# A change to a kernel

A Trainium2 kernel in raw Bass. Each change is traced through the code before it is run; then its result is given, and at the end why.

## The kernel

This version passes the check below. Parts that the changes do not touch are left out, as marked.

~~~python
import concourse.bass as bass
from concourse import mybir
from contextlib import ExitStack
from functools import partial
F32 = mybir.dt.float32
BF16 = mybir.dt.bfloat16
U8 = mybir.dt.uint8
U32 = mybir.dt.uint32
I32 = mybir.dt.int32
ALU = mybir.AluOpType
ACT = mybir.ActivationFunctionType
AX = mybir.AxisListType
P = 128
S = 2048
D = 256
DT = D // P
NT = S // P
# ... lines 18 to 20 left out
SH = 16
COLUMNS = 32
NSH = D // SH
GH = 4
NG = NSH // GH
QC = 512
NQ = S // QC
QT = QC // P
DFF = 1024
FT = DFF // P
E = 8
R = 16
EXPERT_TILES = 2 * NT + E - 1
NEG = -1.0e30
# ... lines 35 to 39 left out
BAND = 64
BAND_PARTS = ((0, P, 0), (P, 3 * P, 0), (3 * P, QC, P))
class Attention:
    def __init__(self, kind, keys, head_dim):
        self.kind, self.keys, self.head_dim = kind, keys, head_dim
        self.tiles = keys // P + (1 if kind == "band" else 0)
        self.halves = head_dim // SH
        self.heads = GH // self.halves
        self.units = self.heads // 2
        self.pairs = [len(self.key_tiles(c)) for c in range(NQ)]
        self.pairs_group = sum(self.pairs)
        self.jobs = [self.heads * QT * len(self.max_chunks(QT * c)) for c in range(NQ)]
        self.jobs_group = sum(self.jobs)
    def key_tiles(self, c):
        if self.kind == "band":
            return list(range(QT // 2))
        if self.kind == "causal":
            return list(range(min(self.tiles, QT * (c + 1))))
        return list(range(self.tiles))
    def first_query(self, c, kt):
        return max(kt - QT * c, 0) * P if self.kind == "causal" else 0
    def key_start(self, i):
        if self.kind == "band":
            return min(max(i * P - BAND, 0), self.keys - P)
        return i * P
    def max_chunks(self, t):
        if self.kind == "band":
            lo, hi = max(t * P - BAND, 0), min((t + 1) * P + BAND, S)
            return [(lo, hi - lo)]
        end = min(self.keys, (t + 1) * P) if self.kind == "causal" else self.keys
        return [(k, min(QC, end - k)) for k in range(0, end, QC)]
def clear_semaphores(nc, held):
    nc.clear_and_free_semaphores(held)
    held.clear()
    nc.all_engine_barrier()
def constants(sb):
    c = {"semaphores": []}
    c["ident"] = sb("ident", [P, P], F32)
# ... lines 78 to 86 stand in the diff
    with ExitStack() as ctx:
        user = ctx.enter_context(nc.sbuf_tensor("user_mask", [1, CTX], U8))
        rows = ctx.enter_context(nc.sbuf_tensor("mask_rows", [1, 3, S], BF16))
        ones = ctx.enter_context(nc.sbuf_tensor("ones_bf", [P, P], BF16))
        done, s_x, s_user, s_rows, s_store, s_ones, s_ones_set, s_zeros = (
            ctx.enter_context(nc.semaphore(n)) for n in ("const_done", "load_x", "load_mask", "mask_rows",
                                                         "store_masks", "ones", "ones_set", "zeros"))
        block = ctx.enter_context(nc.Block())
        @block.sync
        def _(sp):
            sp.dma_start(user[:, :], t["mask"]).then_inc(s_user, 16)
# ... lines 98 to 108 left out
        def _(dve):
# ... lines 110 to 113 left out
            dve.memset(rows[:, 1, CTX:S], NEG).then_inc(s_rows, 1)
            dve.memset(rows[:, 2, CTX:S], NEG).then_inc(s_rows, 1)
            dve.wait_ge(s_user, 16)
            dve.tensor_scalar(rows[:, 2, 0:CTX], user[:, :], 1.0, -NEG, ALU.subtract,
                              ALU.mult).then_inc(s_rows, 1)
        @block.gpsimd
        def _(pool):
            n = 0
            def fill(dst, value):
                nonlocal n
                pool.memset(dst, value).then_inc(done, 1)
                n += 1
                pool.wait_ge(done, n)
            def select(dst, op, fill_value, base, pattern, mult):
                nonlocal n
                pool.affine_select(out=dst, in_=dst, compare_op=op, fill=fill_value, base=base, pattern=pattern,
                                   channel_multiplier=mult).then_inc(done, 1)
                n += 1
                pool.wait_ge(done, n)
            fill(v_grp[:, :, :, :], 1.0)
            for eye in (c["ident"], c["ident_bf"]):
# ... lines 135 to 155 stand in the diff
class RowNorm:
    def __init__(self, nc, name, sb, pb, sem, x_tok, x_fm, cst, gain=None):
        self.x_tok, self.x_fm, self.cst, self.gain = x_tok, x_fm, cst, gain
        self.stat = sb("rn_stat", [P, NT, 6], F32)
        self.mean_var = sb("rn_mean_var", [P, NT, 2], F32)
        self.std = sb("rn_std", [P, NT], F32)
        self.inv = sb("rn_inv", [P, NT], F32)
        self.ps = [pb(f"rn_ps{i}", [P, QC], F32) for i in range(2)] if x_fm is not None else None
        self.s_stat, self.s_mv, self.s_std, self.s_inv, self.s_x, self.s_turn, self.s_fm = map(
            sem, ("rn_stat", "rn_mv", "rn_std", "rn_inv", "rn_x", "rn_turn", "rn_fm"))
        self.per_tile = 3 if gain is not None else 1
# ... lines 167 to 170 left out
    def root(self, act, quad):
        q = slice(quad * 4, quad * 4 + 4)
# ... lines 173 to 175 left out
    def scale(self, dve, quad):
        q = slice(quad * 4, quad * 4 + 4)
# ... lines 178 to 202 left out
def load_stacks(sp, at, g, slot, q_st, k_st, parts_q, parts_k, s_load):
    for n, (qp, kp) in enumerate(zip(Q_PARTS, K_PARTS)):
        rows = slice(n, ROWS_SPLIT, len(Q_PARTS))
        for st, parts, part, length in ((q_st, parts_q, qp, S), (k_st, parts_k, kp, at.keys)):
            src = parts[part, bass.ds(g * GH * SH, GH * SH), 0:length]
            sp.dma_start(st[rows, bass.ds(slot, 1), :, 0:length],
                         src.rearrange("(o j d) n -> d o j n", d=SH, o=1)).then_inc(s_load, 16)
LOADS = 2 * len(Q_PARTS)
class GroupAhead:
    def __init__(self, nc, at, name, maxima, stacks, parts, s_load, mask, cst):
        self.at, self.maxima, self.stacks, self.parts, self.s_load, self.mask = at, maxima, stacks, parts, s_load, mask
        self.window = MaxStream.windows(at)[0]
        self.count = len(self.window.entries)
        self.turn_at = {x: c for (_, c), x in self.window.turn_at.items()}
        self.s_mask = nc.alloc_semaphore(f"{name}_mask")
        cst["semaphores"].append(self.s_mask)
    def start(self, sp):
        for slot in range(2):
            for j in range(GH):
                sp.dma_start(self.stacks[1][ROW_MASK:ROW_MASK + 1, slot, j, 0:self.at.keys],
# ... lines 223 to 226 left out
    def send(self, sp, x, s_read):
        self.maxima.send(sp, self.maxima.s_early, 0, self.turn_at[x], s_read, x + 1)
    def finish(self, sp):
        sp.wait_ge(self.s_mask, 16 * 2 * GH)
    def product(self, pe, x, bank, s_product):
# ... lines 232 to 234 left out
        self.maxima.product(pe, 0, self.window.entries[x], bank, s_product)
    def reduce(self, dve, x, bank, s_read, count):
        self.maxima.reduce(dve, 0, self.window.entries[x], bank, s_read, count)
class StepAhead:
    def __init__(self, nc, name, plan, maxima, q_st, cst):
        self.plan, self.maxima, self.q_st = plan, maxima, q_st
        self.count = plan.ahead
        self.turn_at = {x: s for s, x in plan.turn_entry.items() if x < plan.ahead}
        self.s_ones = nc.alloc_semaphore(f"{name}_ones")
# ... lines 244 to 247 left out
    def load(self, sp, part):
        self.maxima.load(sp, part)
    def send(self, sp, x, s_read):
        self.maxima.send(sp, self.turn_at[x], s_read, x + 1)
    def finish(self, sp):
        sp.wait_ge(self.s_ones, 16)
    def product(self, pe, x, bank, s_product):
        self.maxima.product(pe, x, bank, s_product)
    def reduce(self, dve, x, bank, s_read, count):
        self.maxima.reduce(dve, x, bank, s_read, count)
def project(nc, at, name, x_fm, kv_fm, kv_source, w, bias, v_bias, value_rows, parts_q, parts_k, ahead, cst,
# ... lines 259 to 261 left out
    first = len(units) // DT
# ... lines 263 to 269 left out
    with ExitStack() as ctx:
        def sb(n, shape, dt):
            return ctx.enter_context(nc.sbuf_tensor(f"{name}_{n}", shape, dt))
        def sem(n):
            cst["semaphores"].append(nc.alloc_semaphore(f"{name}_{n}"))
            return cst["semaphores"][-1]
# ... lines 276 to 287 left out
        s_vmm, s_vout, s_clear = sem("vmm"), sem("vout"), sem("clear")
        s_store = [sem(f"store{i}") for i in range(NS)]
        s_wk, s_wv, s_kv, s_pad = sem("wk"), sem("wv"), sem("kv"), sem("pad")
        block = ctx.enter_context(nc.Block())
        @block.sync
        def _(sp):
# ... lines 294 to 301 left out
            for u, (side, m, k, n) in enumerate(units):
                for x in ahead.turn_at:
                    if x in entries_after(u):
                        ahead.send(sp, x, s_read)
# ... lines 306 to 317 left out
            for x in ahead.turn_at:
                if x >= entries_after(len(units) - 1).stop:
                    ahead.send(sp, x, s_read)
# ... lines 321 to 324 left out
        def _(pe):
            def entries(some):
                for x in some:
# ... lines 328 to 342 left out
            for u, (side, m, k, n) in enumerate(units):
                if u == S // QC:
                    pe.wait_ge(s_wk, 16)
                    if kv_source is not None:
                        pe.wait_ge(s_kv, 16)
                        pe.wait_ge(s_pad, 1)
# ... lines 349 to 374 left out
        def _(pool):
            if kv_source is not None:
                pool.memset(kv_fm[:, :, CTX:CTXP], 0.0).then_inc(s_pad, 1)
                pool.wait_ge(s_pad, 1)
            if clear_values is not None:
                pool.memset(clear_values, 1.0).then_inc(s_clear, 1)
# ... lines 381 to 386 left out
        def _(dve):
# ... lines 388 to 394 left out
            def entries(some):
                for x in some:
                    dve.wait_ge(s_product, x + 1)
                    ahead.reduce(dve, x, ps_m[x % 2], s_read, x + 1)
            def v_tiles():
                if clear_values is not None:
                    dve.wait_ge(s_clear, 1)
# ... lines 402 to 421 left out
class MaxStream:
    AHEAD = {"full": 84, "causal": 64, "band": 14}
    @staticmethod
    def sequence(at, groups):
        out, waiting = [], []
        for dg in range(groups):
            for c in range(NQ):
                jobs = [(h, a, i, k, n) for h in range(at.heads) for a in range(QT)
                        for i, (k, n) in enumerate(at.max_chunks(QT * c + a))]
                for job in jobs:
                    out.append(("max", dg, c) + job + (job is jobs[-1],))
# ... lines 433 to 435 left out
                waiting.append((("turn", dg, c), 4))
        return out + [w for w, _ in waiting]
    @classmethod
    def windows(cls, at):
        one, two = cls.sequence(at, 1), cls.sequence(at, 2)
        ahead = cls.AHEAD[at.kind]
        return cls(one[:ahead]), cls(two[ahead:ahead + len(one)]), cls(one[ahead:])
    def __init__(self, entries):
        self.entries = entries
        self.turn_at = {e[1:3]: x for x, e in enumerate(entries) if e[0] == "turn"}
    def spread(self, at):
        starts = {(0, c): sum(at.pairs[:c]) for c in range(NQ)}
        starts[(1, 0)] = at.pairs_group
        due = [(max(starts[step] - 1.5, 1), x + 1) for step, x in self.turn_at.items() if step in starts]
# ... lines 450 to 459 left out
        self.places, done = [], 0
        for k in range(at.pairs_group):
# ... lines 462 to 466 left out
            self.places.append(row)
class BankRing:
    def __init__(self, at, body, end, turn_at, banks):
        self.banks = banks
        self.order = []
        for g in range(NG):
            stream, k = body if g < NG - 1 else end, 0
            for c in range(NQ):
                for i in range(at.pairs[c]):
                    self.order += [("max", g, x) for place in stream.places[k] for x in place]
                    if i == turn_at and g * NQ + c > 0:
# ... lines 478 to 489 left out
class Maxima:
    def __init__(self, nc, at, name, sb, stacks, cst):
        self.at, self.cst = at, cst
        self.q_st, self.k_st = stacks
        self.columns = at.heads * QT
# ... lines 495 to 497 left out
        self.early = len(MaxStream.windows(at)[0].turn_at)
        self.s_found = nc.alloc_semaphore(f"{name}_neg")
        self.s_early = nc.alloc_semaphore(f"{name}_early")
        self.s_sent = nc.alloc_semaphore(f"{name}_negd")
        cst["semaphores"] += [self.s_found, self.s_early, self.s_sent]
    def sent(self, engine, n):
        if type(n) is int and n < self.early:
            engine.wait_ge(self.s_early, 16 * self.at.heads * (n + 1))
        else:
            engine.wait_ge(self.s_sent, 16 * self.at.heads * (n + 1 - self.early))
    def product(self, pe, g, entry, bank, s_product):
        at, q_st, k_st, cst = self.at, self.q_st, self.k_st, self.cst
        dg, c = entry[1:3]
        if entry[0] == "turn":
            pe.wait_ge(self.s_found, (g + dg) * NQ + c + 1)
            pe.transpose(bank[:, :].bitcast(BF16)[0:self.columns, 0:P], self.neg[:, :],
                         cst["ident_bf"][:, :]).then_inc(s_product, 1)
            return
        h, a, i, k, w, last = entry[3:]
        t, slot = QT * c + a, (g + dg) % 2
        out = bank[:, 0:w]
        masked = at.kind == "band" or (at.kind == "causal" and k + w == (t + 1) * P)
        for half in range(at.halves):
            rows = ROW_MASK + 1 if half == 0 else ROWS_SPLIT
            j = at.halves * h + half
            for q in range(0, P, COLUMNS):
                start = t * P + q
                mm = pe.matmul(out[q:q + COLUMNS, :], q_st[0:rows, slot, j, start:start + COLUMNS],
                               k_st[0:rows, slot, j, k:k + w], start=(half == 0),
                               stop=(half == at.halves - 1 and not masked), skip_group_check=True)
        if masked:
            if at.kind == "band":
                m, edge = cst["band_q"][:, k - t * P + BAND:k - t * P + BAND + w], out
            else:
                m, edge = cst["causal_q"][:, :], bank[:, w - P:w]
            for q in range(0, P, COLUMNS):
                mm = pe.matmul(edge[q:q + COLUMNS, :], cst["ident_bf"][:, q:q + COLUMNS], m, start=False, stop=True,
                               skip_group_check=True)
        mm.then_inc(s_product, 1)
    def reduce(self, dve, g, entry, bank, s_read, count):
        dg, c = entry[1:3]
        n = (g + dg) * NQ + c
# ... lines 540 to 544 left out
        h, a, i, k, w, last = entry[3:]
        dve.tensor_reduce(self.part[:, h * QT + a, i:i + 1], bank[:, 0:w], AX.X, ALU.max).then_inc(s_read, 1)
        if last:
# ... lines 548 to 551 left out
    def send(self, queue, s_sent, slot, c, s_read, count):
        queue.wait_ge(s_read, count)
        for h in range(self.at.heads):
            queue.dma_start(self.q_st[ROW_MAX:ROW_MAX + 1, bass.ds(slot, 1), self.at.halves * h,
                                   c * QC:(c + 1) * QC],
                         self.row[h * QT:(h + 1) * QT, :]).then_inc(s_sent, 16)
def attend(nc, at, name, v_tok, parts_q, parts_k, o_tok, stacks, maxima, s_load, closing, cst, behind):
    scale = float(at.head_dim) ** -0.5
    HEADS, UNITS, HALVES = at.heads, at.units, at.halves
# ... lines 561 to 563 left out
    V_FIRST = 6 if at.kind == "band" else 2
    TURN_AT = 1 if at.kind == "band" else 2
    body.spread(at)
    end.spread(at)
    with ExitStack() as ctx:
        def sb(n, shape, dt):
            return ctx.enter_context(nc.sbuf_tensor(f"{name}_{n}", shape, dt))
        def pb(n, shape, dt):
            return ctx.enter_context(nc.psum_tensor(f"{name}_{n}", shape, dt))
        def sem(n):
            cst["semaphores"].append(nc.alloc_semaphore(f"{name}_{n}"))
            return cst["semaphores"][-1]
        inv_den = sb("inv_den", [P, QT, GH, 1], F32)
        o_raw = sb("o_raw", [P, QC], F32)
        prob = sb("prob", [P, 2, HEADS, QC], F32)
        ps_s = [pb(f"ps_s{i}", [P, 2, QC], F32) for i in range(2)]
# ... lines 580 to 585 stand in the diff
        s_msc = sem("msc")
        s_mred = sem("mred")
        s_ocopy = sem("ocopy")
        s_turn = sem("turn")
        s_inv = sem("inv")
        s_norm = sem("norm")
        block = ctx.enter_context(nc.Block())
        def pairs_before(g, c):
            return g * at.pairs_group + sum(at.pairs[:c])
        def entries_before(g):
            return g * total
        def slot(g):
            return g % 2
        @block.sync
        def _(sp):
            load_closing(sp, *closing)
            with sp.Fori(0, NG - 1) as g:
                sp.wait_ge(s_load, 16 * LOADS * (g + 1))
                sp.wait_ge(s_pv, 2 + pairs_before(g, 0))
                load_stacks(sp, at, g + 1, slot(g + 1), q_st, k_st, parts_q, parts_k, s_load)
            sp.wait_ge(s_pv, 2 + pairs_before(NG, 0))
            behind(sp)
        @block.gpsimd
        def _(pool):
            pool.sem_inc(s_prob, 2)
            pool.sem_inc(s_pv, 2)
            pool.sem_inc(s_ocopy, 1)
            pool.sem_inc(s_turn, 1)
            def group(g, stream):
                pool.wait_ge(s_pv, 2 + pairs_before(g, 0))
                for some in (slice(0, V_FIRST), slice(V_FIRST, at.tiles)):
# ... lines 617 to 624 stand in the diff
        def _(pe):
            def scores(g, c, k, kt, u, un, between):
                bank = ps_s[k % 2 if UNITS == 1 else u]
                pe.wait_ge(s_prob, un + 1)
                for hh in range(2):
# ... lines 630 to 639 stand in the diff
                                rows = ROW_MAX + 1 if half == 0 else ROWS_SPLIT
                                j = HALVES * h + half
                                for q in range(0, P, COLUMNS):
# ... lines 643 to 649 stand in the diff
                            key = kt * P + q
                            mm = pe.matmul(bank[q:q + COLUMNS, hh, q0:QC],
# ... lines 652 to 661 stand in the diff
            def times_v(g, c, i, k, kt):
                if i == 0:
                    pe.wait_ge(s_ocopy, g * NQ + c + 1)
                    if c == 0:
                        pe.wait_ge(s_vgrp, 2 * g + 1)
# ... lines 667 to 672 stand in the diff
                    for part, (lo, hi, q0) in enumerate(BAND_PARTS):
                        a = 2 * kt * P + q0
                        for j in range(GH):
                            mm = pe.matmul(ps_o[32 * j:32 * j + 32, a:a + hi - lo], v_grp[:, t + part, j, :],
                                           prob[:, k % 2, j // HALVES, lo:hi], start=(i == 0 and part == 0),
                                           stop=(i == n - 1), skip_group_check=True)
                else:
                    q0 = at.first_query(c, kt)
                    for j in range(GH):
                        mm = pe.matmul(ps_o[32 * j:32 * j + 32, q0:QC], v_grp[:, kt, j, :],
                                       prob[:, k % 2, j, q0:QC],
                                       start=(i == 0), stop=(i == n - 1), skip_group_check=True)
                mm.then_inc(s_pv, 1)
            def bank_free(step):
# ... lines 687 to 691 left out
                else:
                    pe.wait_ge(s_mred, entries_before(user[1]) + user[2] + 1)
# ... lines 694 to 701 left out
            def group(g, stream, before):
                k = 0
                for c in range(NQ):
                    n = g * NQ + c
                    maxima.sent(pe, n)
                    for i, kt in enumerate(at.key_tiles(c)):
                        places = [partial(entries, g, stream, place) for place in stream.places[k]]
                        for u in range(UNITS):
                            scores(g, c, k, kt, u, UNITS * (pairs_before(g, 0) + k) + u, places[u])
                        if UNITS == 1:
                            places[1]()
                        places[2]()
                        if before is not None:
                            times_v(*before)
                        places[3]()
                        if i == TURN_AT and n > 0:
                            turn_out(n - 1)
                        before = (g, c, i, k, kt)
                        k += 1
                return before
            def entries(g, stream, place):
                for x in place:
                    stream_entry(g, stream, x)
            def stream_entry(g, stream, x):
                ahead = [i for i, e in enumerate(stream.entries) if e[1] == 1]
# ... lines 727 to 730 left out
                maxima.product(pe, g, stream.entries[x], ring.bank(step), s_msc)
# ... lines 732 to 737 left out
        def _(act):
            def copy_o(g, c):
                n = g * NQ + c
                act.wait_ge(s_pv, 2 + pairs_before(g, c + 1))
                act.wait_ge(s_turn, n + 1)
                act.activation(o_raw[:, :], ps_o[:, :], ACT.Copy).then_inc(s_ocopy, 1)
            def group(g, first=False):
                k = 0
                for c in range(NQ):
                    for i in range(at.pairs[c]):
                        pair = pairs_before(g, 0) + k
                        act.wait_ge(s_pv, pair + (2 if k == 0 and at.pairs_group % 2 else 1))
                        for u in range(UNITS):
                            un = UNITS * pair + u
                            act.wait_ge(s_scores, un + 1)
                            bank = ps_s[k % 2 if UNITS == 1 else u]
                            q0 = at.first_query(c, at.key_tiles(c)[i])
                            act.activation(prob[:, k % 2, 2 * u:2 * u + 2, q0:QC], bank[:, :, q0:QC], ACT.Exp,
                                           scale=scale).then_inc(s_prob, 1)
# ... lines 757 to 759 left out
            act.wait_ge(s_prob, 2)
# ... lines 761 to 767 left out
        def _(dve):
            def normalise(g, c, like):
# ... lines 770 to 772 left out
                heads = bank[:, :].rearrange("p (a j d) -> p a j d", a=QT, j=GH)
# ... lines 774 to 776 left out
                dve.reciprocal(inv_den[:, :, :, :], heads[:, :, :, SH:SH + 1]).then_inc(s_inv, 1)
                dve.wait_ge(s_inv, n + 1)
                dve.tensor_tensor(o_tok[:, cc * QT:(cc + 1) * QT, bass.ds(gg * GH * SH, GH * SH)]
                                  .rearrange("p a (j d) -> p a j d", d=SH), heads[:, :, :, 0:SH],
                                  inv_den[:, :, :, :].to_broadcast((P, QT, GH, SH)), ALU.mult).then_inc(s_norm, 1)
            def group(g, stream, like):
                k = 0
                for c in range(NQ):
                    for i in range(at.pairs[c]):
                        for place in stream.places[k]:
                            for x in place:
                                count = entries_before(g) + x + 1
                                dve.wait_ge(s_msc, count)
                                maxima.reduce(dve, g, stream.entries[x], ring.bank(("max", like, x)), s_mred, count)
# ... lines 791 to 808 left out
def close_attention(nc, name, x_tok, dst, x_fm, o_tok, closing, keep, cst):
    with ExitStack() as ctx:
        def sb(n, shape, dt):
            return ctx.enter_context(nc.sbuf_tensor(f"{name}_{n}", shape, dt))
        def pb(n, shape, dt):
            return ctx.enter_context(nc.psum_tensor(f"{name}_{n}", shape, dt))
        def sem(n):
            cst["semaphores"].append(nc.alloc_semaphore(f"{name}_{n}"))
            return cst["semaphores"][-1]
# ... lines 818 to 821 left out
        s_turn, s_fm, s_mm, s_base, s_y = map(sem, ("turn", "fm", "mm", "base", "y"))
        norm = RowNorm(nc, name, sb, pb, sem, dst, x_fm, cst, gain)
        LAG = 7
        block = ctx.enter_context(nc.Block())
# ... lines 826 to 895 left out
        self.at, self.name, self.keep, self.mask = at, name, keep, mask
        self.parts_q, self.parts_k, self.values = parts_q, parts_k, values
class Plan:
    LEAD = 5
    TURN_AT = 2
    def __init__(self, segments):
        self.segments = segments
        self.steps = [(si, c, g) for si in range(len(segments)) for c in range(NQ) for g in range(NG)]
        self.pairs, self.first = [], []
        for s, (si, c, g) in enumerate(self.steps):
            self.first.append(len(self.pairs))
            self.pairs += [(s, i, kt) for i, kt in enumerate(segments[si].at.key_tiles(c))]
# ... lines 908 to 916 left out
    def place_entries(self):
        placed, waiting = [], []
        for s, (si, c, g) in enumerate(self.steps):
# ... lines 920 to 923 left out
            weight, all_weight = 0, sum(j[4] + 60 for j in jobs)
# ... lines 925 to 935 left out
        self.places = [[[] for _ in range(4)] for _ in range(self.total)]
# ... lines 937 to 990 left out
class StepMaxima:
    def __init__(self, nc, plan, name, sb, q_st, k_st, masks, cst):
        self.plan, self.cst, self.masks = plan, cst, masks
# ... lines 994 to 999 left out
        self.s_sent = nc.alloc_semaphore(f"{name}_negd")
        self.s_load = [nc.alloc_semaphore(f"{name}_load{i}") for i in range(3)]
        cst["semaphores"] += [self.s_found, self.s_sent] + self.s_load
# ... lines 1003 to 1007 left out
    def load(self, sp, s):
        si, c, g = self.plan.steps[s]
        seg = self.plan.segments[si]
        heads = slice(g * GH * SH, (g + 1) * GH * SH)
# ... lines 1012 to 1026 left out
    def product(self, pe, x, bank, s_product):
        entry = self.plan.entries[x]
        if entry[0] == "turn":
            pe.wait_ge(self.s_found, entry[1] + 1)
            pe.transpose(bank[:, :].bitcast(BF16)[0:GH * QT, 0:P], self.neg[:, :],
                         self.cst["ident_bf"][:, :]).then_inc(s_product, 1)
            return
        s, h, a, i, k, w, last = entry[1:]
# ... lines 1035 to 1040 left out
    def reduce(self, dve, x, bank, s_read, count):
        entry = self.plan.entries[x]
        if entry[0] == "turn":
            if entry[1] > 0:
                dve.wait_ge(self.s_sent, 16 * entry[1])
            dve.tensor_copy(self.row[:, :], bank[:, :].bitcast(BF16)[0:GH * QT, 0:P]).then_inc(s_read, 1)
            return
        s, h, a, i, k, w, last = entry[1:]
# ... lines 1049 to 1054 left out
    def send(self, sp, s, s_read, count):
        sp.wait_ge(s_read, count)
        start = (s % 4) * GH * QC
        sp.dma_start(self.queries[ROW_MAX:ROW_MAX + 1, start:start + GH * QC],
                     self.row[:, :]).then_inc(self.s_sent, 16)
# ... lines 1060 to 1066 left out
def decoder_attention(nc, name, plan, maxima, q_st, x_tok, x_fm, ctx_fm, t, cst):
# ... lines 1068 to 1070 left out
    last = len(plan.steps) - 1
    with ExitStack() as ctx:
        def sb(n, shape, dt):
            return ctx.enter_context(nc.sbuf_tensor(f"{name}_{n}", shape, dt))
        def sem(n):
            cst["semaphores"].append(nc.alloc_semaphore(f"{name}_{n}"))
            return cst["semaphores"][-1]
        inv_den = sb("inv_den", [P, QT, GH, 1], F32)
        o_raw = sb("o_raw", [P, QC], F32)
        prob = sb("prob", [P, 2, GH, QC], F32)
# ... lines 1081 to 1098 left out
        s_scores, s_prob, s_pv, s_msc, s_mred, s_ocopy, s_turn, s_inv_den, s_norm = map(
            sem, ("scores", "prob", "pv", "msc", "mred", "ocopy", "turn", "inv_den", "norm"))
        s_oturn, s_ofm, s_prod, s_base, s_y, s_stat, s_mv, s_std, s_inv, s_x, s_xturn, s_xfm = map(
            sem, ("oturn", "ofm", "prod", "base", "y", "stat", "mv", "std", "inv", "x", "xturn", "xfm"))
        s_w, s_ctx, s_wo, s_pad, s_ones, s_mm, s_exact, s_high, s_rest, s_mid, s_low, s_vmm, s_vout = map(
            sem, ("w", "ctx", "wo", "pad", "ones", "mm", "exact", "high", "rest", "mid", "low", "vmm", "vout"))
        s_store = [sem(f"store{i}") for i in range(2)]
        block = ctx.enter_context(nc.Block())
# ... lines 1107 to 1154 left out
        def _(pe):
            def bank_free(step):
# ... lines 1157 to 1159 left out
                kind = user[0]
                if kind == "max":
                    pe.wait_ge(s_mred, user[1] - plan.ahead + 1)
# ... lines 1163 to 1178 left out
            def scores(p, h):
                s, i, kt = plan.pairs[p]
                n = GH * p + h
                if n >= len(ps_s):
                    pe.wait_ge(s_prob, n - len(ps_s) + 1)
# ... lines 1184 to 1188 left out
            def times_v(p):
                s, i, kt = plan.pairs[p]
# ... lines 1191 to 1195 left out
                pe.wait_ge(s_prob, GH * (p + 1))
# ... lines 1197 to 1217 left out
            def out_product(step):
# ... lines 1219 to 1224 left out
                for m in range(DT):
                    for q in range(0, P, COLUMNS):
                        mm = pe.matmul(plan.bank(step)[q:q + COLUMNS, 0:D], o_fm[:, n % 2, m, q:q + COLUMNS],
                                       wo_sb[:, plan.chunks[k][0], m, :], start=(m == 0), stop=(m == DT - 1),
                                       skip_group_check=True)
# ... lines 1230 to 1238 left out
            def unit_product(step):
                side, m, k, n = plan.unit_list[step[1]]
                if step[1] == 0:
                    pe.wait_ge(s_w, 80)
                    pe.wait_ge(s_ctx, 16)
                    pe.wait_ge(s_pad, 1)
# ... lines 1245 to 1264 left out
            for p in range(plan.total + 32):
                if p < plan.total:
                    if plan.pairs[p][1] == 0:
                        maxima.loaded(pe, step_of(p))
                        pe.wait_ge(maxima.s_sent, 16 * (step_of(p) + 1))
# ... lines 1270 to 1295 left out
        def _(act):
# ... lines 1297 to 1301 left out
            def exponentials(p):
                for h in range(GH):
# ... lines 1304 to 1307 left out
                    act.activation(prob[:, p % 2, h, :], ps_s[n % len(ps_s)][:, :], ACT.Exp,
                                   scale=scale).then_inc(s_prob, 1)
# ... lines 1310 to 1357 left out
        def _(pool):
            bases = 0
            def base(si, n):
# ... lines 1361 to 1368 left out
            pool.memset(ctx_sb[:, :, CTX:CTXP], 0.0).then_inc(s_pad, 1)
# ... lines 1370 to 1387 left out
        def _(dve):
# ... lines 1389 to 1395 left out
            def normalise(s):
                si, c, g = plan.steps[s]
                k = s // NG
                heads = plan.bank(("out", s))[:, :].rearrange("p (a j d) -> p a j d", a=QT, j=GH)
# ... lines 1400 to 1404 left out
                dve.reciprocal(inv_den[:, :, :, :], heads[:, :, :, SH:SH + 1]).then_inc(s_inv_den, 1)
# ... lines 1406 to 1469 left out
def gelu_ffn(nc, name, x_tok, z_tok, x_fm, w1, b1, w2, b2, cst):
    with ExitStack() as ctx:
        def sb(n, shape, dt):
            return ctx.enter_context(nc.sbuf_tensor(f"{name}_{n}", shape, dt))
        def pb(n, shape, dt):
            return ctx.enter_context(nc.psum_tensor(f"{name}_{n}", shape, dt))
        def sem(n):
            cst["semaphores"].append(nc.alloc_semaphore(f"{name}_{n}"))
            return cst["semaphores"][-1]
# ... lines 1479 to 1485 left out
        s_w, s_w2, s_up, s_h, s_dn, s_y, s_base = map(sem, ("w", "w2", "up", "h", "dn", "y", "base"))
        norm = RowNorm(nc, name, sb, pb, sem, x_tok, x_fm, cst)
        block = ctx.enter_context(nc.Block())
# ... lines 1489 to 1563 left out
def route(nc, name, x_fm, gate_w, gate_b, cols, gates, top, sums, spread, cst, load_more=lambda sp: None):
    lora = cols > E
    with ExitStack() as ctx:
        def sb(n, shape, dt):
            return ctx.enter_context(nc.sbuf_tensor(f"{name}_{n}", shape, dt))
        def sem(n):
            cst["semaphores"].append(nc.alloc_semaphore(f"{name}_{n}"))
            return cst["semaphores"][-1]
# ... lines 1572 to 1586 left out
        block = ctx.enter_context(nc.Block())
# ... lines 1588 to 1666 left out
def lora_ffn(nc, name, x_tok, x_fm, gates, top, sums, spread, wi, bi, wo, bo, lora_b, cst):
    with ExitStack() as ctx:
        def sb(n, shape, dt):
            return ctx.enter_context(nc.sbuf_tensor(f"{name}_{n}", shape, dt))
        def sem(n):
            cst["semaphores"].append(nc.alloc_semaphore(f"{name}_{n}"))
            return cst["semaphores"][-1]
# ... lines 1674 to 1688 left out
        block = ctx.enter_context(nc.Block())
        UNITS = NQ * FT
# ... lines 1691 to 1698 left out
        def _(pe):
# ... lines 1700 to 1708 left out
            def second(u):
                c, f = divmod(u, FT)
                pe.wait_ge(s_h1, u + 1)
                pe.matmul(ps_h[u % 4][:, :], lb_sb[:, f * P:(f + 1) * P], spread[:, 1, c * QC:(c + 1) * QC],
                          start=False, stop=True, skip_group_check=True).then_inc(s_two, 1)
# ... lines 1714 to 1795 left out
def place_tokens(nc, name, x_tok, gates, slots, tile_expert, x_slots, s_zero, s_scatter, cst, load_more):
    C = 2 * NT
    with ExitStack() as ctx:
        def sb(n, shape, dt):
            return ctx.enter_context(nc.sbuf_tensor(f"{name}_{n}", shape, dt))
        def sem(n):
            cst["semaphores"].append(nc.alloc_semaphore(f"{name}_{n}"))
            return cst["semaphores"][-1]
        before = sb("before", [P, P], F32)
# ... lines 1805 to 1812 left out
        base = sb("base", [P, E], F32)
# ... lines 1814 to 1820 left out
        block = ctx.enter_context(nc.Block())
# ... lines 1822 to 1878 left out
        def _(pool):
# ... lines 1880 to 1883 left out
            pool.affine_select(out=before[:, :], in_=before[:, :], compare_op=ALU.is_ge, fill=0.0, base=-1,
                               pattern=[[1, P]], channel_multiplier=-1).then_inc(s_const, 1)
# ... lines 1886 to 1900 left out
def expert_ffn(nc, name, x_tok, top, slots, tile_expert, x_slots, y_slots, weights, s_expert, s_biases, s_scatter, out,
# ... lines 1902 to 1906 left out
    with ExitStack() as ctx:
        def sb(n, shape, dt):
            return ctx.enter_context(nc.sbuf_tensor(f"{name}_{n}", shape, dt))
        def sem(n):
            cst["semaphores"].append(nc.alloc_semaphore(f"{name}_{n}"))
            return cst["semaphores"][-1]
# ... lines 1913 to 1934 left out
        s_part, s_first, s_sum, s_out = map(sem, ("part", "first", "sum", "out"))
        s_two = [sem(f"two{i}") for i in range(DEPTH)]
        norm = RowNorm(nc, name, sb, None, sem, x_tok, None, cst)
        block = ctx.enter_context(nc.Block())
# ... lines 1939 to 1965 left out
        def _(pe):
# ... lines 1967 to 1985 left out
            def turn_h(i, first=False):
                for hh in range(HALF):
                    pe.wait_ge(s_hrow, HALF * i + hh + 1)
                    if not first:
                        pe.wait_ge(s_hcol, FT * i + FH * hh - FH)
# ... lines 1991 to 2057 left out
        def _(dve):
# ... lines 2059 to 2064 left out
            def copy_h(i, first=False):
                for hh in range(HALF):
                    dve.wait_ge(s_up, HALF * i + hh + 1)
                    if not first:
                        dve.wait_ge(s_hturn, HALF * i + hh - 1)
                    dve.tensor_copy(h_rows[:, hh, :], ps_h[hh][:, :]).then_inc(s_hrow, 1)
# ... lines 2071 to 2096 left out
def decoder_kernel(nc, t, out):
    nc.disable_value_cache = True
    with ExitStack() as ctx:
        def sb(name, shape, dt, c=ctx):
            return c.enter_context(nc.sbuf_tensor(name, shape, dt))
# ... lines 2102 to 2105 left out
        masks = nc.dram_tensor("key_masks", (3, S), BF16).ap()
# ... lines 2107 to 2111 left out
        cst = constants(sb)
# ... lines 2113 to 2118 left out
        def attention(at, name, kv_source, mask, keep, dst, gamma=None, beta=None, behind=lambda sp: None):
            with ExitStack() as c:
# ... lines 2121 to 2124 left out
                maxima = Maxima(nc, at, name, lambda n, shape, dt: sb(n, shape, dt, c), (q_st, k_st), cst)
# ... lines 2126 to 2162 left out
        with ExitStack() as c:
# ... lines 2164 to 2170 left out
            maxima = StepMaxima(nc, plan, "d1", lambda n, shape, dt: sb(n, shape, dt, c), q_st, k_st, masks, cst)
# ... lines 2172 to 2246 left out
~~~

## The check

Each version is built for the chip and then run in the instruction-level simulator with its race detector on. The run must end, and the outputs must be finite and agree with the reference within bounds. A version can fail by a data race, a semaphore race, a deadlock, NaN or inf, wrong values, a read of memory that it has not written, or a refusal by the build. The simulator fills memory that was never written with NaN and refuses most reads of bytes that still belong to an earlier tile. The race detector takes semaphore waits and drains, with what follows from them, as order. Queue order serves between TensorE's matmuls and transposes, except in the row-tile case below; on another engine it does not order a compute instruction's write after an earlier compute instruction's read, whatever the distance. It also counts as data races, when nothing orders them, two engines on one PSUM bank and 32-partition quadrant, reads included; two matmuls from different row tiles of one tiling mode into one bank and quadrant; and two Pool instructions in which different Q7 cores both read or both write the same 16 partitions, the cores being counted from each operand's start partition. A wait on an engine's compute instruction covers its earlier compute instructions. Most reads of SBUF or PSUM bytes last written under another tensor's name are refused, padding included.

## Change 1, to the kernel above

~~~diff
--- before.py
+++ after.py
@@ -78,9 +78,7 @@
     c["ident_bf"] = sb("ident_bf", [P, P], BF16)
     c["eps"] = sb("eps", [P, 1], F32)
     c["zeros"] = sb("zeros", [P, D], F32)
-    c["causal_k"] = sb("causal_k", [P, P], BF16)
     c["causal_q"] = sb("causal_q", [P, P], BF16)
-    c["band_k"] = sb("band_k", [P, 3, QC], BF16)
     c["band_q"] = sb("band_q", [P, 2 * P], BF16)
     return c
 def prepare(nc, t, c, x_tok, x_fm, masks, q_st, k_st, v_grp):
@@ -135,21 +133,8 @@
                 fill(eye[:, :], 0.0)
                 select(eye[:, :], ALU.not_equal, 1.0, 0, [[-1, P]], 1)
             fill(c["eps"][:, :], EPS)
-            fill(c["causal_k"][:, :], 0.0)
-            select(c["causal_k"][:, :], ALU.is_ge, NEG, 0, [[1, P]], -1)
             fill(c["causal_q"][:, :], 0.0)
             select(c["causal_q"][:, :], ALU.is_ge, NEG, 0, [[-1, P]], 1)
-            fill(c["band_k"][:, :, :], 0.0)
-            fill(c["band_k"][BAND:P, 1, 0:P], NEG)
-            fill(c["band_k"][0:BAND, 2, 3 * P:QC], NEG)
-            for v in range(3):
-                for b in range(4):
-                    block = c["band_k"][:, v, b * P:(b + 1) * P]
-                    shift = BAND if (v, b) in ((1, 0), (2, 3)) else 0
-                    if b % 2 == 0:
-                        select(block, ALU.is_ge, NEG, shift, [[-1, P]], 1)
-                    else:
-                        select(block, ALU.is_ge, NEG, shift, [[1, P]], -1)
             fill(c["band_q"][:, :], 0.0)
             select(c["band_q"][:, :], ALU.is_ge, NEG, 0, [[1, 2 * P]], -1)
             select(c["band_q"][:, :], ALU.is_ge, NEG, 2 * BAND, [[-1, 2 * P]], 1)
@@ -580,6 +565,10 @@
         ring = BankRing(at, body, end, TURN_AT, [pb(f"ps_m{i}", [P, QC], F32) for i in range(3)])
         ps_o = pb("ps_o", [P, QC], F32)
         s_scores = sem("scores")
+        s_clear, s_pad = sem("clear"), sem("pad")
+        cleared = [{"band": 2 + (c == 0 and kt == 0) + (QT * c + 2 * kt + 2 == NT),
+                    "causal": UNITS if kt >= QT * c else 0}[at.kind]
+                   for c in range(NQ) for kt in at.key_tiles(c)]
         s_prob = sem("prob")
         s_pv = sem("pv")
         s_vgrp = sem("vgrp")
@@ -617,8 +606,51 @@
                     pool.tensor_copy(v_grp[:, some, :, 0:SH],
                                      v_tok[:, some, bass.ds(g * GH * SH, GH * SH)]
                                      .rearrange("p t (j d) -> p t j d", d=SH)).then_inc(s_vgrp, 1)
-                for (dg, c), x in stream.turn_at.items():
-                    maxima.send(pool, maxima.s_sent, slot(g + dg), c, s_mred, entries_before(g) + x + 1)
+                k = 0
+                for c in range(NQ):
+                    for kt in at.key_tiles(c):
+                        if at.kind == "band":
+                            clear_outside_band(g, k, QT * c + 2 * kt)
+                        elif kt >= QT * c:
+                            clear_ahead_of_query(g, k, at.first_query(c, kt))
+                        for step, x in stream.turn_at.items():
+                            if any(x in place for place in stream.places[k]):
+                                send(g, step, x)
+                        k += 1
+            def send(g, step, x):
+                maxima.send(pool, maxima.s_sent, slot(g + step[0]), step[1], s_mred, entries_before(g) + x + 1)
+            def clear_ahead_of_query(g, k, q0):
+                for u in range(UNITS):
+                    pool.wait_ge(s_prob, 2 + UNITS * (pairs_before(g, 0) + k) + u + 1)
+                    edge = prob[:, k % 2, 2 * u:2 * u + 2, q0:q0 + P]
+                    pool.affine_select(out=edge, in_=edge, compare_op=ALU.is_ge, fill=0.0, base=0,
+                                       pattern=[[0, 2], [1, P]], channel_multiplier=-1).then_inc(s_clear, 1)
+            def clear_outside_band(g, k, t):
+                pool.wait_ge(s_prob, 2 + pairs_before(g, 0) + k + 1)
+                heads = prob[:, k % 2, :, :].rearrange("p h (b n) -> p h b n", b=4)
+                first, last = t == 0, t + 2 == NT
+                some, fits = slice(2 if first else 0, 3, 2), 1 if first else 2
+                pool.affine_select(out=heads[:, :, some, :], in_=heads[:, :, some, :], compare_op=ALU.is_ge,
+                                   fill=0.0, base=0, pattern=[[0, HEADS], [0, fits], [-1, P]],
+                                   channel_multiplier=1).then_inc(s_clear, 1)
+                some, fits = slice(1, 2 if last else 4, 2), 1 if last else 2
+                pool.affine_select(out=heads[:, :, some, :], in_=heads[:, :, some, :], compare_op=ALU.is_ge,
+                                   fill=0.0, base=0, pattern=[[0, HEADS], [0, fits], [1, P]],
+                                   channel_multiplier=-1).then_inc(s_clear, 1)
+                if first:
+                    pool.memset(heads[BAND:P, :, 0, :], 0.0).then_inc(s_pad, 1)
+                    pool.wait_ge(s_pad, pads(g, k) + 1)
+                    pool.affine_select(out=heads[:, :, 0, :], in_=heads[:, :, 0, :], compare_op=ALU.is_ge, fill=0.0,
+                                       base=BAND, pattern=[[0, HEADS], [-1, P]],
+                                       channel_multiplier=1).then_inc(s_clear, 1)
+                if last:
+                    pool.memset(heads[0:BAND, :, 3, :], 0.0).then_inc(s_pad, 1)
+                    pool.wait_ge(s_pad, pads(g, k) + 1)
+                    pool.affine_select(out=heads[:, :, 3, :], in_=heads[:, :, 3, :], compare_op=ALU.is_ge, fill=0.0,
+                                       base=BAND, pattern=[[0, HEADS], [1, P]],
+                                       channel_multiplier=-1).then_inc(s_clear, 1)
+            def pads(g, k):
+                return 2 * g + (0 if k == 0 else 1)
             for g in range(NG):
                 group(g, body if g < NG - 1 else end)
         @block.tensor
@@ -630,10 +662,6 @@
                     h = 2 * u + hh
                     if at.kind == "band":
                         t = QT * c + 2 * kt
-                        edge = 1 if t == 0 else 2 if t + 2 == NT else 0
-                        for q in range(0, P, COLUMNS):
-                            pe.matmul(bank[q:q + COLUMNS, hh, :], cst["ident_bf"][:, q:q + COLUMNS],
-                                      cst["band_k"][:, edge, :], start=True, stop=True, skip_group_check=True)
                         for n, (lo, hi, q0) in enumerate(BAND_PARTS):
                             key, qs = at.key_start(t + n), t * P + q0
                             for half in range(HALVES):
@@ -643,7 +671,8 @@
                                     mm = pe.matmul(bank[q:q + COLUMNS, hh, lo:hi],
                                                    k_st[0:rows, bass.ds(slot(g), 1), j, key + q:key + q + COLUMNS],
                                                    q_st[0:rows, bass.ds(slot(g), 1), j, qs:qs + hi - lo],
-                                                   start=False, stop=True, skip_group_check=True)
+                                                   start=(half == 0), stop=(half == HALVES - 1),
+                                                   skip_group_check=True)
                     else:
                         q0 = at.first_query(c, kt)
                         for q in range(0, P, COLUMNS):
@@ -652,10 +681,6 @@
                                            k_st[0:ROW_MAX + 1, bass.ds(slot(g), 1), h, key:key + COLUMNS],
                                            q_st[0:ROW_MAX + 1, bass.ds(slot(g), 1), h, c * QC + q0:(c + 1) * QC],
                                            start=True, stop=True, skip_group_check=True)
-                        if at.kind == "causal" and kt >= QT * c:
-                            for q in range(0, P, COLUMNS):
-                                mm = pe.matmul(bank[q:q + COLUMNS, hh, q0:q0 + P], cst["ident_bf"][:, q:q + COLUMNS],
-                                               cst["causal_k"][:, :], start=False, stop=True, skip_group_check=True)
                     if hh == 0:
                         between()
                 mm.then_inc(s_scores, 1)
@@ -667,6 +692,8 @@
                 if c == (1 if at.kind == "band" else 0) and i == (0 if at.kind == "band" else V_FIRST):
                     pe.wait_ge(s_vgrp, 2 * g + 2)
                 pe.wait_ge(s_prob, 2 + UNITS * (pairs_before(g, 0) + k + 1))
+                if cleared[k]:
+                    pe.wait_ge(s_clear, g * sum(cleared) + sum(cleared[:k + 1]))
                 n = at.pairs[c]
                 if at.kind == "band":
                     t = QT * c + 2 * kt
~~~

### Trace

1. The diff, hunk by hunk.
- Hunk 1 removes the SBUF constants `causal_k` and `band_k`.
- Hunk 2 removes their Pool fills and selects in `prepare`; the counter `n` on `done` runs shorter.
- Hunk 3 adds semaphores `s_clear`, `s_pad` and the list `cleared`, one entry per pair of a group.
- Hunk 4 moves `maxima.send` into a per-pair loop on Pool and adds `affine_select` and `memset` on `prob`.
- Hunk 5 removes the `band_k` matmuls into `ps_s`, which carried `start=True`.
- Hunk 6 changes the band score matmuls to `start=(half == 0), stop=(half == HALVES - 1)`.
- Hunk 7 removes the `causal_k` matmuls.
- Hunk 8 adds `pe.wait_ge(s_clear, ...)` in `times_v`.

2. Removed blocks. Each `fill` and `select` waits on its own count `n`, so these waits shrink together. Any other engine's wait on `done` is left out. The removed matmuls carried no wait. In the causal case `mm.then_inc(s_scores, 1)` now attaches to the last score matmul, and the Trainium skill, "TensorE: Matmul & The Clock Gate", states that matmuls complete in program order. No printed line still names the removed constants.

3. The dictionary in `cleared`. Its keys are "band" and "causal" only, so kind "full" would raise at build. The lines that call `attend` are left out; `decoder_attention` is a separate routine. Not decidable here.

4. Accumulation flags, band. The loop order is part `n`, then `half`, then `q`. Part 0 writes columns 0:128 with start on half 0 and adds half 1; then part 1 writes 128:384, then part 2 writes 384:512. The Trainium skill, "PSUM — Partial Sum Buffer", states that a start clears bits, not data, over the bank and the written quadrants. Part 1's start comes after part 0 is complete, so no open group loses its bits. Each `q` is its own quadrant, and `hh` selects its own 2 KiB bank. The three parts cover 0:512, so the Exp reads only freshly written columns.

5. Counts on `s_clear`, band. `key_tiles` gives kt 0, 1; eight pairs per group; t = 0, 2, ..., 14. `cleared` = [3,2,2,2,2,2,2,3], sum 18. Pool increments: k=0 two selects plus the `first` one, 3; k=3 gives 2; k=7 (t+2 = 16) gives 3. PE waits 3 at g=0, k=0; 9 at k=3; 18 at k=7; 21 at g=1, k=0. One engine increments, and each wait equals the full count up to pair k. `s_pad`: `pads(0,0)+1` = 1, `pads(0,7)+1` = 2, `pads(1,0)+1` = 3, one increment each. These agree.

6. Counts, causal. Pairs are 4, 8, 12, 16 when keys cover S, 40 per group. Cleared pairs have kt ≥ 4c: k = 0..3, 8..11, 20..23, 36..39, each with UNITS increments. Pool waits `s_prob` ≥ 2 + UNITS·pair + u + 1. `s_prob` starts at 2 and the Exp of unit un brings it to un + 3, which is that value. The band wait 2 + pair + 1 matches when UNITS = 1, which the `ps_s[k % 2 if UNITS == 1 ...]` choice and `j // HALVES` suit; the head size is left out.

7. Ordering on `prob`. Exp write, then Pool select through `s_prob`, then PE read through `s_clear`. Within a group, the next Exp into slot k % 2 is pair p+2, which waits `s_pv` ≥ p + 3, the increment of `times_v(p)`, which itself waited on `s_clear`. The chain is closed. The next Pool access to that slot waits on that Exp, so Pool against Pool across pairs is ordered too.

8. Neighbouring Pool instructions within one pair. The first select covers blocks 0 and 2, the second 1 and 3: disjoint bytes, both starting at partition 0, so each core keeps its partitions. At `first`, `memset(heads[BAND:P, :, 0, :])` starts at partition 64, so cores counted from 64 write partitions 64..127. The preceding selects there touch blocks 2, 1, 3 (`slice(2, 3, 2)`, `slice(1, 4, 2)`), with no wait between them and the memset. Does the different-core rule bite? The bytes are disjoint. The check words the rule as the same 16 partitions written by different cores; whether it needs common bytes, the Trainium skill does not say, its warning concerns reading what another core wrote. That read is the following select on block 0, held by `pool.wait_ge(s_pad, pads(g, k) + 1)`, which also covers the two earlier selects. At `last` the memset starts at partition 0, and the selects touch blocks 0, 2 and 1. This leaves a residual risk at k=0 only.

9. Shapes. With t middle, `heads[:, :, 0:3:2, :]` is [128, HEADS, 2, 128] against pattern counts HEADS, 2, 128. At `first` the count is 1 and `fits` is 1. Operands are SBUF float32, legal for Pool.

10. Mask values. The predicates equal the removed ones: even blocks p − n ≥ 0, odd blocks n − p ≥ 0, base 64 on blocks (first, 0) and (last, 3), with partitions 64:128 and 0:64 zeroed. Causal: n − p ≥ 0 on columns q0:q0+128 for two heads. The fill is 0.0, which is what exp of NEG gave. The denominator comes from the ones column of `v_grp` through the same `prob`.

11. Overflow. The Exp now runs on unmasked scores minus a maximum taken over masked scores (`causal_q`, `band_q`). A masked key can exceed that maximum. Causal query 0 sees one key; the exponent is the score gap times `scale`. Float32 overflows near an exponent of 88. The select and memset replace such values rather than multiplying them. Input sizes are left out, so this stays a possibility.

12. Deadlock over the moved sends. A send for entry x placed at pair k is issued after clear(k) and waits `s_mred` ≥ x+1. PE issues that entry in trip k among `places[0..3]`; `places[3]` follows `times_v(k-1)`, which needs clear(k−1), earlier on Pool. Clear(k) needs Exp(k), which needs scores(k) and `times_v(k-2)`. PE needs the send at `maxima.sent(pe, n)`, before the first pair of step n. `due` is `starts[step] - 1.5`, so the turn is placed at a pair before that step starts; the placing lines are left out. For step c=1, band, start 2, due 1: placed at pair 0 or 1, both ahead of pair 2. The last group uses `end`, whose places cover its turns likewise. Group entry `pool.wait_ge(s_pv, 2 + pairs_before(g, 0))` needs `times_v` of the previous last pair, issued after scores(0) and `places[2]`; the (1,0) send and the last clear precede it on Pool. No cycle follows from the printed lines.

13. Send order. Sends on `s_sent` follow placement order, which is entry order, as before. The reduce lines guarding `self.row` are left out.

14. Weighing. No certain fault appears. Possible ones: the "full" key at build, the partition-64 memset beside unwaited selects, overflow in Exp. The riskiest new access is that memset and the select on block 0, closed by `pool.wait_ge(s_pad, pads(g, k) + 1)`. The forecast is a pass.

Verdict before the run: it passes the check (chance of passing: 62 in 100).

### Result

The version failed with a data race.

~~~text
RaceCondition: Serialization hazard (Pool instruction with Q7 core 4 writing SBUF partitions 64-79 then Pool instruction with Q7 core 0 writing SBUF partitions 64-79): the earlier instruction is Pool instruction #36 and engine Pool is only synchronized with Pool instructions through #32 when the current instruction issues; two Q7 cores both reading, or both writing, the same 16 SBUF partitions at the same time can corrupt data and hang the Pool engine (seen on trn2 hardware). Make the Pool engine wait for the earlier instruction's completion before it issues the current one.
Earlier instruction:
I-1137 :  PL TensorScalarAffineSelect out=[dt.float32@a0_att_prob_set+128:[[2048, 128], [256, 4], [1, 128]]] in=[R[Pool_zero], dt.float32@a0_att_prob_set+128:[[2048, 128], [256, 4], [1, 128]]] base=0 pattern=[[0, 2], [0, 2], [1, 128]] channel_multiplier=-1 compare_op=AluOpType.is_ge fill_value=nan  update:S[a0_att_clear]++1
Current instruction:
I-1138 :  PL Memset out=[dt.float32@a0_att_prob_set+131072:[[2048, 64], [512, 2], [1, 128]]] mode=Const constant=0  update:S[a0_att_pad]++1
~~~

## Trying a fix

Step 8 named this risk. Pool #36 is the second select, where core 4 writes partitions 64-79; the `memset` from `BAND` gives them to core 0, while Pool is synchronized only through #32. The `memset` needs a completion wait before it. The `memset` at `last` starts at partition 0, so cores match.

~~~diff
--- before.py
+++ after.py
@@ -639,4 +639,5 @@
                                    channel_multiplier=-1).then_inc(s_clear, 1)
                 if first:
+                    pool.wait_ge(s_clear, g * sum(cleared) + sum(cleared[:k]) + 2)
                     pool.memset(heads[BAND:P, :, 0, :], 0.0).then_inc(s_pad, 1)
                     pool.wait_ge(s_pad, pads(g, k) + 1)
~~~

At `first`, k is 0 and both selects of the pair have been issued, so the wait asks for 18g + 2, which Pool itself reaches: no deadlock. The wait covers #36 and all earlier Pool work, and the existing `s_pad` wait holds the next select. The counts that the tensor engine waits for stay as they are. Exp overflow, the moved sends and the causal part have not been reached yet; they are the remaining risk, and a pass is more likely. Chance of passing: 80 in 100.

The patched version passed the check.

The run confirms the wait before the `memset` and shows that `last` passes without one; the patched version was not run on a chip. It cures the fault by completion order and gives up only the overlap of the `memset` with the Pool instructions before it, the two selects among them. The forecast says that Exp overflow has "not been reached yet"; the `s_prob` wait had already put this pair's Exp before the selects, so only the later pairs' Exp was still to come.

## Why change 1 failed

The check's rule decides the case: two Pool instructions whose different Q7 cores write the same 16 partitions must be ordered, the cores being counted from each operand's start partition. Common bytes are not required. In the passing kernel `fill(c["band_k"][BAND:P, 1, 0:P], NEG)` was protected by the `pool.wait_ge(done, n)` after every fill and select. The message reports possible corruption and hangs, seen on trn2.

The trace in hindsight. Step 8 found the pair, then set it aside: "The bytes are disjoint." It assumed that the rule might need common bytes. The check's wording names only the same 16 partitions, so the fault was certain at g=0, k=0, not "a residual risk". The removed partition-64 fill, fenced by waits on `done`, pointed the same way.

Step 14 is false where it says "No certain fault appears", and it looks for the risk on the wrong side of the memset: the wait `pool.wait_ge(s_pad, pads(g, k) + 1)` comes after the memset and holds the select on block 0, but nothing orders the memset after the two selects before it.

The band counts of step 5 hold on recount. The "full" key and the unmasked Exp stand unchanged in the patched version, which passed, so neither fails this check.

To carry over. When a change adds a Pool instruction whose operand starts at another partition than those of the Pool instructions around it, count the cores from each start partition. Where different cores both read or both write the same 16 partitions, look for a completion wait between the two instructions, before the new instruction as well as after it. Disjoint columns do not close the check's rule.
